# A change to a kernel

A Trainium2 kernel in raw Bass. Each change is traced through the code before it is run; then its result is given, and at the end why.

## The inputs

From the reference program:

~~~python
kernel_name = 'mk_decoder_postln_d2_seqx_r8_03e50f'
~~~

The reference program's inputs, by name, type and shape:

~~~text
x: float32 [128, 64, 128]
ctx_1024: float32 [128, 64, 128]
mask_Bx1xS2_if1: int32 [128, 1, 64]
L0_attn_Wq: float32 [128, 128]
L0_attn_Wk: float32 [128, 128]
L0_attn_Wv: float32 [256, 128]
L0_attn_Wg: float32 [256, 128]
L0_attn_Wgk1: float32 [32, 128]
L0_attn_Wgk2: float32 [128, 32]
L0_attn_bgk2: float32 [128]
L0_attn_Wout: float32 [128, 256]
L0_attn_rms_w: float32 [64]
L0_xattn_Wq: float32 [128, 128]
L0_xattn_bq: float32 [128]
L0_xattn_Wk: float32 [128, 128]
L0_xattn_bk: float32 [128]
L0_xattn_Wo: float32 [128, 128]
L0_xattn_bo: float32 [128]
L0_ffn_w_gate: float32 [512, 128]
L0_ffn_w_up: float32 [512, 128]
L0_ffn_w_down: float32 [128, 512]
L1_attn_W_attn: float32 [128, 384]
L1_attn_b_attn: float32 [384]
L1_attn_W_proj: float32 [128, 128]
L1_attn_b_proj: float32 [128]
L1_attn_temperature: float32 [1]
L1_xattn_Wq: float32 [128, 128]
L1_xattn_Wk: float32 [128, 128]
L1_xattn_Wv: float32 [128, 128]
L1_xattn_Wo: float32 [128, 128]
L1_ffn_base_w: float32 [128, 128]
L1_ffn_base_b: float32 [128]
L1_ffn_lora_A: float32 [128, 8]
L1_ffn_lora_B: float32 [8, 8, 128]
L1_ffn_router_w: float32 [8, 128]
L1_ffn_router_b: float32 [8]
~~~

## The kernel

This version passes the check below. Parts that the changes do not touch are left out, as marked.

~~~python
from contextlib import ExitStack
import numpy as np
import concourse.bass as bass
from concourse import mybir
SUBLAYERS = 6
NSEQ, SEQ, D = 128, 64, 128
P = 128
TILE = 2 * SEQ
NT = NSEQ * SEQ // TILE
G = 4
NG = NT // G
GW = G * TILE
H, HD = 16, 8
OH = H // 2
QH = H // 4
# ... lines 16 to 22 left out
LN_EPS = 1e-5
# ... lines 24 to 33 left out
X = mybir.AxisListType.X
# ... lines 35 to 84 left out
def back(g, p, t, k, groups=NG):
    over, t = (t - k) // G, (t - k) % G
    g, p = g + over, (p + over) % 2
    if not 0 <= g < groups:
        return None
    return g, p, t
class Part:
    def __init__(self, early=None, halves=(), lag=0, parts=2 * G, groups=NG, body=None, drain=None, prepare=None):
        self.early, self.halves, self.lag, self.parts = early, halves, lag, parts
        self.groups, self.body, self.drain, self.prepare = groups, body, drain, prepare or (lambda stage, g: None)
    def ahead(self, t):
        for n in range(t * self.parts // G, (t + 1) * self.parts // G):
            self.early(0, 0, n)
    def slot(self, n):
        for half in self.halves:
            half(n // G, n // G % 2, n % G)
# ... lines 101 to 108 left out
        before = slotted[i - 1] if i else None
        after = slotted[i + 1] if i + 1 < len(slotted) else mix
# ... lines 111 to 127 left out
    before = slotted[-1]
# ... lines 129 to 132 left out
class Counts:
# ... lines 134 to 136 left out
        self.last, self.base, self.adopted = {}, {}, {}
# ... lines 138 to 150 left out
    def await_tile(self, eng, name, g, t):
        self.wait(eng, name, g * G + (t + 1))
    def await_nth(self, eng, name, g, n, per):
        self.wait(eng, name, g * per + n)
# ... lines 155 to 157 left out
    def free_group(self, eng, name, g, per, turn=2):
        if not (isinstance(g, int) and g < turn):
            self.wait(eng, name, (g - turn) * per + per)
    def free_last(self, eng, name, g, t, k):
        if isinstance(g, int) and g * G + t < k:
            return
        self.wait(eng, name, g * G + (t + 1 - k))
# ... lines 165 to 182 left out
    b.dm, b.sm, b.sv, b.dm2, b.v1, b.v2, b.vv, b.shift = (
        sb(n, [P, G], F32) for n in ("dm", "sm", "sv", "dm2", "v1", "v2", "vv", "shift"))
    b.rstd = sb("rstd", [P, 2, G], F32)
    b.nshift = sb("nshift", [P, 2, G], F32)
NORM_SEMS = ("out_done", "h", "stats", "rstd", "norm")
NORM_OPS = 10
def vector_residual(nc, eng, sh, b, c, g, p, t, out_ps):
    c.await_tile(eng, "out_done", g, t)
    c.free_tile(eng, "norm", g, t)
    nc.vector.tensor_tensor(b.h[:, p, t, :], out_ps, tokens(sh, g, t, 1), ALU.add).then_inc(c["h"], 1)
    c.await_tile(eng, "h", g, t)
# ... lines 194 to 196 left out
def pool_moments(nc, eng, sh, b, c, g, p):
    st = b.stats[:, p, :, :]
    half = D // 2
    c.await_tile(eng, "stats", g, G - 1)
    nc.gpsimd.tensor_tensor(b.dm[:, :], st[:, :, 1], st[:, :, 4], ALU.subtract).then_inc(c["rstd"], 1)
    nc.gpsimd.tensor_tensor(b.sm[:, :], st[:, :, 1], st[:, :, 4], ALU.add).then_inc(c["rstd"], 1)
    nc.gpsimd.tensor_tensor(b.sv[:, :], st[:, :, 2], st[:, :, 5], ALU.add).then_inc(c["rstd"], 1)
    c.await_nth(eng, "rstd", g, 3, NORM_OPS)
    nc.gpsimd.tensor_tensor(b.dm2[:, :], b.dm[:, :], b.dm[:, :], ALU.mult).then_inc(c["rstd"], 1)
    nc.gpsimd.tensor_scalar(b.v1[:, :], b.sv[:, :], 1.0 / D, LN_EPS, ALU.mult, ALU.add).then_inc(c["rstd"], 1)
    c.await_nth(eng, "rstd", g, 4, NORM_OPS)
    nc.gpsimd.tensor_scalar(b.v2[:, :], b.dm2[:, :], half / 2.0 / D, 1.0, ALU.mult, ALU.mult).then_inc(c["rstd"], 1)
    c.await_nth(eng, "rstd", g, 6, NORM_OPS)
    nc.gpsimd.tensor_tensor(b.vv[:, :], b.v1[:, :], b.v2[:, :], ALU.add).then_inc(c["rstd"], 1)
    c.await_nth(eng, "rstd", g, 7, NORM_OPS)
    c.free_group(eng, "norm", g, G)
    nc.gpsimd.tensor_tensor(b.rstd[:, p, :], b.vv[:, :], sh.neg_half[:, :], ALU.pow).then_inc(c["rstd"], 1)
    c.await_nth(eng, "rstd", g, 8, NORM_OPS)
    nc.gpsimd.tensor_tensor(b.shift[:, :], b.sm[:, :], b.rstd[:, p, :], ALU.mult).then_inc(c["rstd"], 1)
    c.await_nth(eng, "rstd", g, 9, NORM_OPS)
    nc.gpsimd.tensor_scalar(b.nshift[:, p, :], b.shift[:, :], -0.5, 1.0, ALU.mult, ALU.mult).then_inc(c["rstd"], 1)
def scalar_normalise(nc, eng, sh, b, c, g, p, t):
    c.await_nth(eng, "rstd", g, NORM_OPS, NORM_OPS)
    nc.scalar.activation(tokens(sh, g, t, 1), b.h[:, p, t, :], ACT.Identity,
                         bias=b.nshift[:, p, t:t + 1], scale=b.rstd[:, p, t:t + 1]).then_inc(c["norm"], 1)
def quads(S):
    return S[:, :].rearrange("q (r n) -> q r n", n=512)[:, :, 0:QH * SEQ].rearrange("q r (j k) -> q r j k", k=SEQ)
def tensor_scores(nc, S, still, spread, start=True, stop=True):
# ... lines 225 to 231 left out
def pool_spread(nc, eng, c, spread, flat, heads):
    for j in range(QH):
        nc.gpsimd.tensor_scalar(spread[:, :, :, j, :].rearrange("q t s k -> q (t s) k"),
                                flat.rearrange("q (a k) -> q a k", k=SEQ), heads[:, j:j + 1], 1.0,
                                ALU.mult, ALU.mult).then_inc(c["spread"], 1)
def vector_softmax_in(nc, eng, c, S, mx, pe_in, g, t):
    pp = t % 2
    c.await_tile(eng, "scores", g, t)
    m = mx[:, pp, :].rearrange("q (r j) -> q r j", j=QH)
    nc.vector.tensor_reduce(m, quads(S), X, ALU.max).then_inc(c["mx"], 1)
    c.await_tile(eng, "mx", g, t)
    c.free_last(eng, "exp", g, t, 2)
    nc.vector.tensor_tensor(pe_in[:, pp, :].rearrange("q (r j k) -> q r j k", j=QH, k=SEQ), quads(S),
                            m.unsqueeze(3).to_broadcast([P, 4, QH, SEQ]), ALU.subtract).then_inc(c["sub"], 1)
# ... lines 246 to 248 left out
def attention_over_keys(nc, sh, ac, am, prev):
    with ExitStack() as ctx:
        b = Shared()
        def sb(name, shape, dt=F32):
            return ctx.enter_context(nc.sbuf_tensor(f"keys_{name}", shape, dt))
        def kept(name, shape, dt=F32):
            return sh.ctx.enter_context(nc.sbuf_tensor(f"keys_{name}", shape, dt, side="right"))
        def bank(name, n=1):
# ... lines 257 to 260 left out
        qscale = [kept(f"qscale_{kind}", [P, 1]) for kind in ("causal", "masked")]
# ... lines 262 to 273 left out
        kT, qT = sb("kT", [P, 2, GW]), sb("qT", [P, 2, GW])
        spread = sb("spread", [P, 2, G, 2, QH, SEQ])
        mx = sb("mx", [P, 2, H])
        pe_in = sb("pe_in", [P, 2, H * SEQ])
        pexp = sb("pexp", [P, 2, H * SEQ])
        pT = sb("pT", [P, 2, 8, P])
        rinv = sb("rinv", [P, 2, P])
        oT = sb("oT", [P, 2, P])
        assert nc.sbuf_base <= sh.early_end
        start_at(nc, ctx, "keys", sh.ffn_end)
        vz = sb("vz", [P, 2, G, 2, 4, 96])
        start_at(nc, ctx, "keys_f", max(nc.sbuf_base, sh.second_end))
        bias_left_f, bias_right_f = sb("bias_left_f", [P, TILE]), sb("bias_right_f", [P, H * SEQ])
        S = bank("S", 4)
# ... lines 288 to 304 left out
        c.last = {**{n: ("sub", 2 * NT) for n in range(4)}, 4: ("v", 4 * NG), 5: ("pT", 4 * NT),
                  6: ("h", 2 * NT), 7: ("h", 2 * NT)}
        stage.normed = lambda eng, g: eng.wait_ge(c["norm"], (g + 1) * G)
        @stage.on("sync")
        def _(sp):
            sp.wait_ge(c["prep"], PREP)
# ... lines 311 to 317 left out
                    c.free_tile(sp, "scores", g, G - 1)
# ... lines 319 to 322 left out
        def _(pool):
            def prepare(stage_, g):
                if stage_ == 2 and 4 <= g < 4 + 2 * G:
                    nc.gpsimd.memset(vz[:, (g - 4) // G, (g - 4) % G, :, :, :], 0.0).then_inc(c["zeros"], 1)
            def early(g, p, part):
# ... lines 328 to 333 left out
                    c.free_tile(pool, "scores", g, G - 1)
# ... lines 335 to 340 left out
            def slot(g, p, t):
# ... lines 342 to 345 left out
        def _(pe):
            def prepare(stage_, g):
                if stage_ == 0 and g == 0:
                    pe.wait_ge(c["weights"], NW)
                    pe.wait_ge(c["prep"], 2)
# ... lines 351 to 376 left out
            def early(g, p, part):
                causal = g < NG
                if g == 0 and part == 0:
                    pe.wait_ge(c["prep"], PREP)
# ... lines 381 to 388 left out
                if part == 6:
                    c.await_nth(pe, "qT", g, 1, 1)
# ... lines 391 to 398 left out
                    last.then_inc(c["v_done"], 1)
            def scores(g, p, t):
# ... lines 401 to 403 left out
                if t == 0:
                    c.await_nth(pe, "spread", g, QH, QH)
                    c.await_nth(pe, "qT", g, 1, 1)
# ... lines 407 to 422 left out
                last.then_inc(c["scores"], 1)
# ... lines 424 to 443 left out
            def turn(g, p, t, half):
                if g == 0 and t == 0 and half == 0:
                    prev.c.freed(pe, 5)
                if half == 0:
                    c.await_tile(pe, "exp", g, t)
# ... lines 449 to 456 left out
            def output(g, p, t):
                c.await_tile(pe, "oT", g, t)
# ... lines 459 to 474 left out
        def _(act):
# ... lines 476 to 484 left out
            def early(g, p, part):
                causal = g < NG
                if g == 0 and part == 0:
                    act.wait_ge(c["prep"], PREP)
# ... lines 489 to 493 left out
                if part == 4:
                    c.await_nth(act, "q_done", g, 1, 1)
                    c.free_tile(act, "scores", g, G - 1)
                    nc.scalar.activation(qT[:, p, :], E_[:, :], ACT.Identity, bias=bq[:, 0:1] if causal else 0.0,
                                         scale=qscale[0 if causal else 1][:, 0:1]).then_inc(c["qT"], 1)
                if part == 6:
                    c.await_nth(act, "v_done", g, 1, 1)
# ... lines 501 to 516 left out
            def second(g, p, t):
# ... lines 518 to 521 left out
                if n := back(g, p, t, 0, 2 * NG):
                    gg, _, tt = n
                    if gg == 0 and tt == 0:
                        nc.scalar.preload_act_table_set("exp_and_others")
                    c.await_tile(act, "sub", gg, tt)
                    c.free_last(act, "pT_done", 2 * gg, 2 * tt + 1, 4)
                    nc.scalar.activation(pexp[:, tt % 2, :], pe_in[:, tt % 2, :], ACT.Exp).then_inc(c["exp"], 1)
            return Part(early, (first, second), 7, groups=2 * NG)
        @stage.on("vector")
        def _(dve):
            def prepare(stage_, g):
                if stage_ == 0 and g == -1:
                    dve.wait_ge(c["weights"], NW)
                    nc.vector.memset(ones[:, :], 1.0).then_inc(c["rinv"], 1)
                    nc.vector.tensor_scalar(temp[:, :], temp[:, :], float(np.sqrt(8.0)), None, ALU.mult) \
                        .then_inc(c["rinv"], 1)
                    dve.wait_ge(c["rinv"], 2)
                    nc.vector.tensor_scalar(bv_all[:, :], ones[:, :], bv[:, 0:1], None, ALU.mult).then_inc(c["prep"], 1)
                    nc.vector.reciprocal(qscale[0][:, :], temp[:, :]).then_inc(c["prep"], 1)
                if stage_ == 0 and g == 0:
                    dve.wait_ge(c["bo"], 1)
                    nc.vector.tensor_tensor(bo[:, :], bo[:, :], OB[1][:, 2 * P:2 * P + D], ALU.add).then_inc(c["bo"], 1)
                if stage_ == 0 and g == 6:
                    nc.vector.tensor_copy(bias_left[:, :], bias_left_f[:, :]).then_inc(c["prep"], 1)
                    nc.vector.tensor_copy(bias_right[:, :], bias_right_f[:, :]).then_inc(c["prep"], 1)
                    dve.wait_ge(c["prep"], 2)
                    nc.vector.tensor_scalar(bq[:, :], bq[:, :], qscale[0][:, 0:1], None, ALU.mult).then_inc(c["prep"], 1)
                    nc.vector.memset(qscale[1][:, :], float(1 / np.sqrt(8.0))).then_inc(c["prep"], 1)
                    nc.vector.memset(mask_one[:, :], 1.0).then_inc(c["prep"], 1)
                    nc.vector.tensor_copy(mask_f[:, :], mask_i[:, :]).then_inc(c["prep"], 1)
                    dve.wait_ge(c["prep"], 8)
                    nc.vector.tensor_scalar(mask_b[:, :], mask_f[:, :], 0.0, NEG, ALU.is_equal, ALU.mult) \
                        .then_inc(c["prep"], 1)
            R0 = 2
            def weighted(g, p, t):
                o = OB[t % 2]
                c.await_tile(dve, "pv", g, t)
                c.free_last(dve, "oT", g, t, 2)
                nc.vector.reciprocal(rinv[:, t % 2, :], o[:, P:2 * P]).then_inc(c["rinv"], 1)
                dve.wait_ge(c["rinv"], g * G + (t + 1 + R0))
                c.free_last(dve, "out_done", g, t, 2)
                nc.vector.tensor_tensor(oT[:, t % 2, :], o[:, 0:P], rinv[:, t % 2, :], ALU.mult).then_inc(c["oT"], 1)
            def slot(g, p, t):
                if n := back(g, p, t, 3, 2 * NG):
                    weighted(*n)
                if n := back(g, p, t, 0, 2 * NG):
                    vector_softmax_in(nc, dve, c, S, mx, pe_in, n[0], n[2])
                if n := back(g, p, t, 3, 2 * NG):
                    gg, p2, tt = n
                    if tt == 0 and gg < NG:
                        c.await_nth(dve, "xr", gg, 1, 1)
                    vector_residual(nc, dve, sh, b, c, gg, p2, tt, OB[tt % 2][:, 2 * P:2 * P + D])
            return Part(lambda g, p, part: None, (lambda g, p, t: None, slot), 3, groups=2 * NG, prepare=prepare)
        return stage
# ... lines 576 to 581 stand in the diff
            return sh.ctx.enter_context(nc.sbuf_tensor(f"cross_{name}", shape, dt, side="right"))
        def bank(name, n=1):
            return ctx.enter_context(nc.psum_tensor(f"cross_{name}", [P, n * 512], F32))
        wq, wk, wo = (kept(n, [P, D]) for n in ("wq", "wk", "wo"))
        bq, bk, bo = kept("bq", [P, 1]), kept("bk", [P, 1]), kept("bo", [P, D])
        heads, qscale = kept("heads", [P, QH]), kept("qscale", [P, 1])
        cT = sh.cT
# ... lines 589 to 598 stand in the diff
        start_at(nc, ctx, "cross", sh.second_end)
        b.xT = sb("xT", [P, 2, GW])
        kT, qT = sb("kT", [P, 2, GW]), sb("qT", [P, 2, GW])
        vtok = sb("vtok", [P, 2, G, D])
        spread[0] = sb("spread0", [P, G, 2, QH, SEQ])
        S = bank("S", 4)
        E_ = bank("E")
        OB = bank("O", 2)
# ... lines 607 to 613 stand in the diff
                 (bq[:, :], a["bq"].rearrange("(n a) -> n a", a=1)), (bk[:, :], a["bk"].rearrange("(n a) -> n a", a=1)),
                 (bo[:, :], a["bo"].rearrange("(a n) -> a n", a=1).to_broadcast([P, D]))]
# ... lines 616 to 622 stand in the diff
            for g in range(NG):
                c.free_group(sp, "k_done", g, 1)
                sp.dma_start(cT[:, g % 2, :], a["ctx_T"][:, bass.ds(g * GW, GW)]).then_inc(c[f"ctx{g % 2}"], 16)
        @stage.on("gpsimd")
        def _(pool):
            def early(g, p, part):
                if g == 0 and part == 0:
                    pool.wait_ge(c["weights"], NW)
                if part == 2:
                    c.await_nth(pool, "qT", g, 1, 1)
                    c.free_tile(pool, "scores", g, G - 1)
                    pool_spread(nc, pool, c, spread[p][:, :, :, :, :], qT[:, p, :], heads)
                if part == 6:
                    x = tokens(sh, g).rearrange("q (t d) -> q t d", d=D)
                    c.await_nth(pool, "xT_done", g, 1, 1)
                    nc.gpsimd.tensor_tensor(x, x, bo[:, :].unsqueeze(1).to_broadcast([P, G, D]), ALU.add) \
                        .then_inc(c["xr"], 1)
            def scale_values(g, p, t):
                pp = t % 2
                c.await_tile(pool, "rinv", g, t)
# ... lines 643 to 646 left out
                c.free_last(pool, "pv", g, t, 2)
                nc.gpsimd.tensor_tensor(
                    vz[:, pp, :, :].rearrange("q r (j c) -> q (r j) c", c=40)[:, :, 0:HD],
                    vtok[:, p, t, :].rearrange("q (h c) -> q h c", c=HD),
                    rinv[:, pp, :].unsqueeze(2).to_broadcast([P, H, HD]), ALU.mult).then_inc(c["vz"], 1)
            def halve(g, p, t):
                if g == 0 and t == 0:
                    nc.gpsimd.memset(vz[:, :, :, :], 0.0).then_inc(c["zeros"], 1)
                if n := back(g, p, t, 2):
                    scale_values(*n)
                if n := back(g, p, t, 1):
# ... lines 658 to 666 stand in the diff
            return Part(early, (halve, rest), 3)
        @stage.on("tensor")
        def _(pe):
            def project(w, src, name):
                nc.tensor.matmul(E_[:, :], w[:, :], src, start=True, stop=True).then_inc(c[name], 1)
            def early(g, p, part):
                if g == 0 and part == 0:
                    pe.wait_ge(c["weights"], NW)
                    pe.wait_ge(c["prep"], PREP)
                    prev.c.freed(pe, 4)
                if part == 0:
                    c.free_group(pe, "v", g, 1, turn=1)
# ... lines 679 to 683 left out
                if part == 1:
                    c.await_nth(pe, "xT", g, 1, 1)
                    project(wq, b.xT[:, p, :], "q_done")
                if part == 3:
                    c.await_nth(pe, "qT", g, 1, 1)
                    pe.wait_ge(c[f"ctx{p}"], (g - p) * 8 + 16)
                    project(wk, cT[:, p, :], "k_done")
                if part == 5:
                    c.await_nth(pe, "kT", g, 1, 1)
                    for t in range(G):
                        last = nc.tensor.transpose(E_[:, t * TILE:(t + 1) * TILE], kT[:, p, t * TILE:(t + 1) * TILE],
                                                   sh.ident[:, :])
                    last.then_inc(c["v_done"], 1)
            def scores(g, p, t):
                if g == 0 and t == 0:
                    prev.c.freed(pe, 0, 1, 2, 3)
                if t == 0:
# ... lines 701 to 706 stand in the diff
                if g == 0 and t == 0:
                    prev.c.freed(pe, 5, 6)
                c.await_tile(pe, "vz", g, t)
                c.free_last(pe, "oT", g, t, 1)
                for j in range(QH):
                    for s in range(2):
                        rows = slice(s * SEQ, (s + 1) * SEQ)
                        for r in range(4):
                            last = nc.tensor.matmul(OB[32 * r:32 * r + 32, s * 512:s * 512 + SEQ],
                                                    vz[rows, t % 2, r, 32 * j:32 * j + 32],
                                                    pexp[rows, t, (4 * r + j) * SEQ:(4 * r + j + 1) * SEQ],
                                                    start=j == 0, stop=j == QH - 1)
                last.then_inc(c["pv"], 1)
            def output(g, p, t):
                if g == 0 and t == 0:
                    prev.c.freed(pe, 7)
                c.await_tile(pe, "oT", g, t)
                c.free_last(pe, "h", g, t, 1)
                nc.tensor.matmul(OUT[:, t * D:(t + 1) * D], oT[:, t % 2, :, :].rearrange("q s k -> q (s k)"), wo[:, :],
# ... lines 726 to 736 left out
        def _(act):
            def early(g, p, part):
                if g == 0 and part == 0:
                    act.wait_ge(c["prep"], PREP)
# ... lines 741 to 744 left out
                if part == 1:
                    c.await_nth(act, "q_done", g, 1, 1)
                    c.free_group(act, "spread", g, QH)
                    nc.scalar.activation(qT[:, p, :], E_[:, :], ACT.Identity, bias=bq[:, 0:1], scale=qscale[:, 0:1]) \
                        .then_inc(c["qT"], 1)
                if part == 3:
                    c.await_nth(act, "k_done", g, 1, 1)
                    c.free_tile(act, "scores", g, G - 1)
                    c.free_group(act, "v_done", g, 1)
                    nc.scalar.activation(kT[:, p, :], E_[:, :], ACT.Identity, bias=bk[:, 0:1]).then_inc(c["kT"], 1)
                if part == 5:
                    c.await_nth(act, "v_done", g, 1, 1)
                    c.free_tile(act, "vz", g, G - 1)
                    nc.scalar.activation(vtok[:, p, :, :].rearrange("q t d -> q (t d)"), E_[:, :], ACT.Copy) \
                        .then_inc(c["v"], 1)
            def first(g, p, t):
                if n := back(g, p, t, 3):
                    gg, _, tt = n
                    c.await_tile(act, "pv", gg, tt)
                    c.free_last(act, "out_done", gg, tt, 2)
                    nc.scalar.activation(oT[:, tt % 2, :, :],
                                         OB[:, :].rearrange("q (s n) -> q s n", n=512)[:, :, 0:SEQ], ACT.Copy) \
                        .then_inc(c["oT"], 1)
            def second(g, p, t):
                if n := back(g, p, t, 7):
# ... lines 770 to 799 stand in the diff
                        c.await_nth(dve, "xr", gg, 1, 1)
                    vector_residual(nc, dve, sh, b, c, gg, p2, tt, OUT[:, tt * D:(tt + 1) * D])
                if n := back(g, p, t, 1):
                    invert_sums(*n)
            return Part(lambda g, p, part: None, (lambda g, p, t: None, slot), 3, prepare=prepare)
        return stage
def live(g):
    return 0 <= g < NG
def gated_linear_attention(nc, sh, a):
    with ExitStack() as ctx:
        b = Shared()
        def sb(name, shape, dt=F32):
            return ctx.enter_context(nc.sbuf_tensor(f"gla_{name}", shape, dt))
        def bank(name, n=1):
# ... lines 814 to 820 left out
        bias, ones = sb("bias", [3, G, D], BF16), sb("ones", [3, P], BF16)
# ... lines 822 to 845 left out
        b.stats, b.mv = sb("stats", [P, 2, G, 6]), sb("mv", [P, 2, G, 2])
        b.ve, b.rstd, b.shift, b.nshift = (sb(n, [P, 2, G]) for n in ("ve", "rstd", "shift", "nshift"))
# ... lines 848 to 889 left out
        c.last = {**{n: ("at", 2 * NG * AT) for n in range(GH)}, 4: ("ex", NG * G), 5: ("yT", 2 * NG),
                  6: ("yT", 2 * NG), 7: ("h", 2 * NG)}
        stage.normed = lambda eng, g: eng.wait_ge(c["norm"], (g + 1) * G)
        @stage.on("gpsimd")
        def _(pool):
# ... lines 895 to 931 left out
            def norm_scales(g, p):
                c.await_nth(pool, "moments", g, G, G)
# ... lines 934 to 973 left out
            return Part(body=body, drain=drain)
        @stage.on("tensor")
        def _(pe):
# ... lines 977 to 998 left out
            def queries(g, p):
                c.await_nth(pe, "xT", g, 1, 1)
                free_pair(pe, "yT", g, 0, 1, 2)
                nc.tensor.matmul(EB[:, :], wq[:, :], b.xT[:, p, :], start=True, stop=True).then_inc(c["q_done"], 1)
            def keys(g, p):
                c.await_nth(pe, "qT", g, 1, 1)
# ... lines 1005 to 1139 left out
            return Part(body=body, drain=drain)
        @stage.on("scalar")
        def _(act):
# ... lines 1143 to 1150 left out
            def softplus(g):
# ... lines 1152 to 1155 left out
                nc.scalar.activation(ze[:, :], za[:, :], ACT.Exp, scale=-1.0).then_inc(c["ze"], 1)
                c.await_nth(act, "ze", g, 1, 1)
                nc.scalar.activation(zl[:, :], ze[:, :], ACT.Ln, bias=1.0).then_inc(c["zl"], 1)
            def queries(g, p):
                c.await_nth(act, "q_done", g, 1, 1)
                c.free_group(act, "gram", g, 2)
                nc.scalar.activation(qu[:, p, :, 0:SEQ], EB[:, :].rearrange("q (s k) -> q s k", k=SEQ), ACT.Copy) \
                    .then_inc(c["qT"], 1)
# ... lines 1164 to 1200 left out
            def inverse_roots(g):
# ... lines 1202 to 1204 left out
                nc.scalar.activation(r0[:, :], lns[:, :], ACT.Exp, scale=-0.5).then_inc(c["r_exp"], 1)
# ... lines 1206 to 1210 left out
            def normalise(g, p, t):
                c.await_nth(act, "rstd", g, 4, 4)
                nc.scalar.activation(tokens(sh, g, t, 1), b.h[:, p, t, :], ACT.Identity,
                                     bias=b.nshift[:, p, t:t + 1], scale=b.rstd[:, p, t:t + 1]).then_inc(c["norm"], 1)
# ... lines 1215 to 1275 left out
            return Part(body=body, drain=drain)
        @stage.on("vector")
        def _(dve):
# ... lines 1279 to 1281 left out
            nc.vector.tensor_scalar(wq[:, :], wq[:, :], float(GDK) ** -0.5, None, ALU.mult).then_inc(c["scaled"], 1)
            dve.wait_ge(c["split"], 1)
            nc.vector.tensor_tensor(rest1[:, :], b3[:, :], cut0[:, :], ALU.subtract).then_inc(c["split"], 1)
# ... lines 1285 to 1288 left out
            nc.vector.tensor_tensor(rest2[:, :], rest1[:, :], cut1[:, :], ALU.subtract).then_inc(c["split"], 1)
# ... lines 1290 to 1299 left out
            nc.vector.tensor_copy(bias[:, :, :], b3[:, :].unsqueeze(1).to_broadcast([3, G, D])).then_inc(c["split"], 1)
# ... lines 1301 to 1306 left out
            def upper(g, p, i):
                c.await_nth(dve, "ex", g, 2 * i + 2, G)
                c.await_nth(dve, "qT", g, 1, 1)
# ... lines 1310 to 1343 left out
            def mean_square(g, p):
                c.await_nth(dve, "ss", g, 2, 2)
                c.free_group(dve, "r", g, R, turn=1)
                nc.vector.tensor_scalar(sse[:, :], ss[:, p, :], 1.0 / GDV, LN_EPS, ALU.mult, ALU.add).then_inc(c["r"], 1)
            def refine_roots(g):
# ... lines 1349 to 1353 left out
                nc.vector.tensor_scalar(r3[:, :], r2[:, :], -0.5, 1.5, ALU.mult, ALU.add).then_inc(c["r"], 1)
# ... lines 1355 to 1375 left out
            def moments(g, p):
                c.await_nth(dve, "stats", g, G, G)
                c.free_group(dve, "rstd", g, 4)
                for t in range(G):
                    nc.vector.bn_aggr(b.mv[:, p, t, :], b.stats[:, p, t, :]).then_inc(c["moments"], 1)
# ... lines 1381 to 1419 left out
            return Part(body=body, drain=drain)
        return stage
def quantised_ffn(nc, sh, a, prev):
    with ExitStack() as ctx:
        b = Shared()
        def sb(name, shape, dt=F32):
            return ctx.enter_context(nc.sbuf_tensor(f"ffn_{name}", shape, dt))
        def kept(name, shape, dt=F32):
            return sh.ctx.enter_context(nc.sbuf_tensor(f"ffn_{name}", shape, dt, side="right"))
        def bank(name, dt=F32):
# ... lines 1430 to 1433 left out
        b.mv = sb("mv", [P, 2, G, 2])
        b.ve, b.rstd, b.shift, b.nshift = (sb(n, [P, 2, G]) for n in ("ve", "rstd", "shift", "nshift"))
# ... lines 1436 to 1468 left out
        c.last = {0: ("hh", NT), 1: ("hh", NT), 2: ("hh", NT), 3: ("hh", NT), 4: ("xqT", NG), 5: ("hqT", NT),
                  6: ("h", NT), 7: ("h", NT)}
        stage.normed = lambda eng, g: eng.wait_ge(c["norm"], g + 1)
        @stage.on("gpsimd")
        def _(pool):
            nc.gpsimd.memset(ones[:, :], 1.0).then_inc(c["ones"], 1)
            nc.gpsimd.memset(back_off[:, :], -HALF_OFFSET).then_inc(c["ones"], 1)
            def early(g, p, part):
                if g == 0 and part == 0:
                    pool.wait_ge(c["prep"], 1)
                if part == 0:
# ... lines 1480 to 1491 left out
                    nc.gpsimd.tensor_scalar(xr[:, p, :], xp[:, p, :], 1.0, ROUND_HALF, ALU.mult, ALU.add) \
# ... lines 1493 to 1498 left out
            def quantise_inner(g, p, t):
# ... lines 1500 to 1502 left out
                c.await_tile(pool, "hm", g, t)
                c.free_tile(pool, "inverse", g, t)
                nc.gpsimd.tensor_scalar(h3[:, p, s], hm[:, p, s], fl[:, p, s], 1 / 127.0, ALU.max, ALU.mult) \
                    .then_inc(c["hscale"], 1)
                c.await_tile(pool, "hscale", g, t)
                c.free_tile(pool, "h", g, t)
                nc.gpsimd.tensor_scalar(ho[:, p, s], h3[:, p, s], ud[:, p, s], 1.0, ALU.mult, ALU.mult) \
                    .then_inc(c["ho"], 1)
                c.await_tile(pool, "inverse", g, t)
                c.free_last(pool, "hqT_done", g, t, 2)
# ... lines 1513 to 1530 stand in the diff
                if (n := back(g, p, t, 3)) and n[2] == G - 1:
                    norm_scales(n[0], n[1])
            return Part(early, (slot,), 3, parts=G)
        @stage.on("tensor")
        def _(pe):
            def prepare(stage_, g):
                if stage_ == 0 and g == -1:
# ... lines 1538 to 1542 left out
            def early(g, p, part):
                if g == 0 and part == 0:
                    pe.wait_ge(c["prep"], 1)
                if g == 0 and part == 2:
                    prev.c.freed(pe, 4)
                if part == 2:
                    c.await_nth(pe, "xr", g, 1, 1)
                    c.free_group(pe, "xqT", g, 1, turn=1)
# ... lines 1551 to 1554 left out
            def slot(g, p, t):
                if n := back(g, p, t, 2):
                    gg, _, tt = n
                    if gg == 0 and tt == 0:
                        prev.c.freed(pe, 5, 6, 7)
                    c.await_tile(pe, "hr", gg, tt)
# ... lines 1561 to 1565 left out
                if n := back(g, p, t, 0):
                    gg, pp, tt = n
                    if gg == 0 and tt == 0:
                        prev.c.freed(pe, 0, 1, 2, 3)
                    c.await_nth(pe, "xqT", gg, 1, 1)
                    c.free_last(pe, "hh", gg, tt, 2)
                    x = xqT[:, pp, tt * TILE:(tt + 1) * TILE]
                    nc.tensor.matmul(GB[tt % 2][:, :], x, wi[0][:, :], start=True, stop=True).then_inc(c["gu"], 1)
                    nc.tensor.matmul(UB[tt % 2][:, :], x, wi[1][:, :], start=True, stop=True).then_inc(c["gu"], 1)
                if n := back(g, p, t, 2):
                    gg, _, tt = n
                    c.await_tile(pe, "hqT", gg, tt)
                    c.free_last(pe, "h", gg, tt, 2)
# ... lines 1579 to 1582 left out
            return Part(early, (slot,), 2, parts=G, prepare=prepare)
        @stage.on("scalar")
        def _(act):
            def early(g, p, part):
                if g == 0 and part == 0:
                    act.wait_ge(c["ones"], 2)
                if part == 2:
                    c.await_nth(act, "xqT_done", g, 1, 1)
                    c.free_group(act, "gu", g, 2 * G)
# ... lines 1592 to 1598 stand in the diff
                last.then_inc(c["norm"], 1)
            def slot(g, p, t):
                if n := back(g, p, t, 2):
                    gg, _, tt = n
                    c.await_tile(act, "hqT_done", gg, tt)
                    c.free_last(act, "out_done", gg, tt, 2)
                    nc.scalar.activation(hqT[:, tt % 2, :], HT[:, 0:INNER], ACT.Identity, bias=back_off[:, 0:1]) \
                        .then_inc(c["hqT"], 1)
                if n := back(g, p, t, 0):
                    gg, pp, tt = n
                    if gg == 0 and tt == 0:
                        nc.scalar.preload_act_table_set("silu_and_others")
                    if tt == 0:
                        c.await_nth(act, "gs", gg, 1, 1)
                    c.await_nth(act, "gu", 2 * gg, 2 * tt + 1, G)
                    c.free_last(act, "hh", gg, tt, 2)
                    nc.scalar.activation(sg[:, tt % 2, :], GB[tt % 2][:, :], ACT.Silu,
                                         scale=gs[:, pp, tt:tt + 1]).then_inc(c["sg"], 1)
                if (n := back(g, p, t, 4)) and n[2] == G - 1:
# ... lines 1618 to 1620 left out
        def _(dve):
            def prepare(stage_, g):
# ... lines 1623 to 1631 left out
                if stage_ == 0 and g == 4:
# ... lines 1633 to 1648 left out
                    last.then_inc(c["prep"], 1)
            def early(g, p, part):
# ... lines 1651 to 1663 left out
            def gate_up(g, p, t):
                c.await_tile(dve, "sg", g, t)
# ... lines 1666 to 1669 left out
            def largest(g, p, t):
                c.await_tile(dve, "hh", g, t)
                c.free_tile(dve, "hscale", g, t)
                nc.vector.tensor_reduce(hm[:, p, t:t + 1], hh[:, t % 2, :], X, ALU.max, apply_absolute_value=True) \
                    .then_inc(c["hm"], 1)
            def scale_inner(g, p, t):
                s = slice(t, t + 1)
                c.await_tile(dve, "hscale", g, t)
                c.free_tile(dve, "hr", g, t)
                nc.vector.reciprocal(hs[:, p, s], h3[:, p, s]).then_inc(c["inverse"], 1)
            def residual(g, p, t):
                c.await_tile(dve, "out_done", g, t)
                c.await_tile(dve, "ho", g, t)
                if t == 0:
                    c.free_group(dve, "norm", g, 1)
                nc.vector.scalar_tensor_tensor(b.h[:, p, t, :], OUT[t % 2][:, t * D:(t + 1) * D],
                                               ho[:, p, t:t + 1], tokens(sh, g, t, 1), ALU.mult, ALU.add) \
                    .then_inc(c["h"], 1)
            def stats(g, p, t):
                c.await_tile(dve, "h", g, t)
# ... lines 1690 to 1703 stand in the diff
                if cur:
# ... lines 1705 to 1711 stand in the diff
        b = Shared()
        def sb(name, shape, dt=F32):
            return ctx.enter_context(nc.sbuf_tensor(f"mix_{name}", shape, dt))
        def kept(name, shape, dt=F32):
            return sh.ctx.enter_context(nc.sbuf_tensor(f"mix_{name}", shape, dt, side="right"))
        def bank(name, n=1):
            return ctx.enter_context(nc.psum_tensor(f"mix_{name}", [P, n * 512], F32))
# ... lines 1719 to 1722 left out
        b.stats, b.mv = sb("stats", [P, 2, G, 6]), sb("mv", [P, 2, G, 2])
        b.ve, b.rstd, b.shift, b.nshift = (sb(n, [P, 2, G]) for n in ("ve", "rstd", "shift", "nshift"))
# ... lines 1725 to 1728 left out
        bias, ones = kept("bias", [3, 2, D], BF16), kept("ones", [3, P], BF16)
        small_bias = kept("small_bias", [3, G, W], BF16)
        mx, esum, rm = (sb(n, [P, G]) for n in ("mx", "esum", "rm"))
# ... lines 1732 to 1760 left out
        def _(pool):
            nc.gpsimd.memset(ones[:, :], 1.0).then_inc(c["zeros"], 1)
            nc.gpsimd.memset(small_bias[:, :, :], 0.0).then_inc(c["zeros"], 1)
            def norm_scales(g, p):
                c.await_nth(pool, "moments", g, G, G)
# ... lines 1766 to 1782 left out
        def _(pe):
# ... lines 1784 to 1845 left out
        def _(act):
# ... lines 1847 to 1850 left out
            def exponentials(g):
                c.await_nth(act, "lg", g, 1, 1)
                nc.scalar.activation(ee[:, :, :], lg[:, :, :], ACT.Exp).then_inc(c["ee"], 1)
# ... lines 1854 to 1858 left out
            def normalise(g, p):
                c.await_nth(act, "rstd", g, 4, 4)
                for t in range(G):
                    nc.scalar.activation(tokens(sh, g, t, 1), b.h[:, p, t, :], ACT.Identity,
                                         bias=b.nshift[:, p, t:t + 1], scale=b.rstd[:, p, t:t + 1]).then_inc(c["norm"], 1)
# ... lines 1864 to 1874 left out
        def _(dve):
            def prepare(stage_, g):
                if stage_ == 0 and g == 8:
# ... lines 1878 to 1881 left out
                    nc.vector.tensor_tensor(rest1[:, :], b3[:, :], cut0[:, :], ALU.subtract).then_inc(c["split"], 1)
# ... lines 1883 to 1885 left out
                    nc.vector.tensor_tensor(rest2[:, :], rest1[:, :], cut1[:, :], ALU.subtract).then_inc(c["split"], 1)
# ... lines 1887 to 1897 left out
                    nc.vector.tensor_copy(bias[:, :, :], b3[:, 0:D].unsqueeze(1).to_broadcast([3, 2, D])).then_inc(c["split"], 1)
                    nc.vector.tensor_copy(small_bias[:, :, 0:E], b3[:, D:].unsqueeze(1).to_broadcast([3, G, E])) \
                        .then_inc(c["split"], 1)
            def logits(g):
                c.await_nth(dve, "small", g, 1, 1)
                x = logits_of(g)[:, :, 0:E]
                nc.vector.tensor_reduce(mx[:, :], x, X, ALU.max).then_inc(c["mx"], 1)
                c.await_nth(dve, "mx", g, 1, 1)
                nc.vector.tensor_tensor(lg[:, :, :], x, mx[:, :].unsqueeze(2).to_broadcast([P, G, E]), ALU.subtract) \
                    .then_inc(c["lg"], 1)
            def gates(g, p):
                c.await_nth(dve, "ee", g, 1, 1)
                nc.vector.tensor_reduce(esum[:, :], ee[:, :, :], X, ALU.add).then_inc(c["route"], 1)
# ... lines 1911 to 1917 left out
                nc.vector.tensor_tensor(
                    outer[:, p, :, :].rearrange("q j (e r) -> q j e r", r=R),
                    logits_of(g)[:, :, E:].unsqueeze(2).to_broadcast([P, G, E, R]),
                    gt[:, :, :].unsqueeze(3).to_broadcast([P, G, E, R]), ALU.mult).then_inc(c["outer"], 1)
# ... lines 1922 to 1932 left out
            def moments(g, p):
                c.await_nth(dve, "stats", g, G, G)
                free(dve, "rstd", g, 4, 2)
                for t in range(G):
                    nc.vector.bn_aggr(b.mv[:, p, t, :], b.stats[:, p, t, :]).then_inc(c["moments"], 1)
# ... lines 1938 to 1948 left out
def decoder(nc, d, out):
    sh = Shared()
    sh.dram, sh.counts = d, []
    with ExitStack() as ctx:
# ... lines 1953 to 1968 left out
        w, bias = d["L1_attn_W_attn"], d["L1_attn_b_attn"]
# ... lines 1970 to 1983 left out
        with nc.Block() as block:
            @block.sync
            def _(sp):
# ... lines 1987 to 2006 left out
            def _(pool):
# ... lines 2008 to 2010 left out
            def _(pe):
                sequence([stage.programs["tensor"](pe) for stage in stages])
            @block.scalar
            def _(act):
                sequence([stage.programs["scalar"](act) for stage in stages])
            @block.vector
            def _(dve):
# ... lines 2018 to 2052 left out
~~~

## The check

Each version is built for the chip and then run in the instruction-level simulator with its race detector on. The run must end, and the outputs must be finite and agree with the reference within bounds. A version can fail by a data race, a semaphore race, a deadlock, NaN or inf, wrong values, a read of memory that it has not written, or a refusal by the build. The simulator fills memory that was never written with NaN and refuses most reads of bytes that still belong to an earlier tile.

## Change 1, to the kernel above

~~~diff
--- before.py
+++ after.py
@@ -576,6 +576,7 @@
 def attention_over_queries(nc, sh, a, prev):
     with ExitStack() as ctx:
         b = Shared()
+        LEFT = 3
         def sb(name, shape, dt=F32):
             return ctx.enter_context(nc.sbuf_tensor(f"cross_{name}", shape, dt))
         def kept(name, shape, dt=F32):
@@ -589,10 +590,10 @@
         norm_buffers(sb, b)
         spread = [None, sb("spread1", [P, G, 2, QH, SEQ])]
         vz = sb("vz", [P, 2, 4, 160])
-        mx = sb("mx", [P, 2, H])
-        pe_in = sb("pe_in", [P, 2, H * SEQ])
+        least = sb("least", [P, 2, H])
+        pe_in = sb("pe_in", [P, 2, LEFT, QH, SEQ])
         pexp = sb("pexp", [P, 4, H * SEQ])
-        pairs = sb("pairs", [P, 2, H * SEQ // 2])
+        pairs = sb("pairs", [P, 2, LEFT, QH, SEQ // 2])
         sums, rinv = sb("sums", [P, 2, H]), sb("rinv", [P, 2, H])
         oT = sb("oT", [P, 2, 2, SEQ])
         assert nc.sbuf_base <= sh.early_end
@@ -607,7 +608,7 @@
         OUT = bank("OUT")
         c = Counts(sh, nc, "cross")
         c.new(*NORM_SEMS, "weights", "zeros", "prep", "ctx0", "ctx1", "xr", "xT_done", "xT", "k_done", "kT",
-              "q_done", "qT", "spread", "v_done", "v", "scores", "mx", "sub", "exp", "paired", "sums", "rinv", "vz",
+              "q_done", "qT", "spread", "v_done", "v", "scores", "mx", "sub", "direct", "exp", "paired", "sums", "rinv", "vz",
               "pv", "oT")
         loads = [(wq[:, :], a["wq"]), (wk[:, :], a["wk"]), (wo[:, :], a["wo"]),
                  (heads[:, :], sh.dram["quad_heads"]),
@@ -616,7 +617,7 @@
         NW = 16 * len(loads)
         PREP, ZEROS = 2, 1
         stage = Stage(sh, c, loads)
-        c.last = {**{n: ("sub", NT) for n in range(4)}, 4: ("v", NG), 5: ("oT", NT), 6: ("oT", NT), 7: ("h", NT)}
+        c.last = {**{n: ("exp", NT) for n in range(4)}, 4: ("v", NG), 5: ("oT", NT), 6: ("oT", NT), 7: ("h", NT)}
         stage.normed = lambda eng, g: eng.wait_ge(c["norm"], (g + 1) * G)
         @stage.on("sync")
         def _(sp):
@@ -658,9 +659,9 @@
                     gg, _, tt = n
                     c.await_tile(pool, "exp", gg, tt)
                     c.free_last(pool, "sums", gg, tt, 2)
-                    ev = pexp[:, tt, :].rearrange("q (h f k) -> q h f k", h=H, f=2)
-                    nc.gpsimd.tensor_tensor(pairs[:, tt % 2, :].rearrange("q (h k) -> q h k", h=H),
-                                            ev[:, :, 0, :], ev[:, :, 1, :], ALU.add).then_inc(c["paired"], 1)
+                    ev = pexp[:, tt, :].rearrange("q (r j k) -> q r j k", r=4, j=QH)[:, 0:LEFT, :, :]
+                    nc.gpsimd.tensor_tensor(pairs[:, tt % 2, :, :, :], ev[:, :, :, 0:SEQ // 2], ev[:, :, :, SEQ // 2:],
+                                            ALU.add).then_inc(c["paired"], 1)
             def rest(g, p, t):
                 if (n := back(g, p, t, 3)) and n[2] == G - 1:
                     pool_moments(nc, pool, sh, b, c, n[0], n[1])
@@ -701,6 +702,7 @@
                     c.await_nth(pe, "spread", g, QH, QH)
                     c.await_nth(pe, "kT", g, 1, 1)
                 c.free_last(pe, "sub", g, t, 1)
+                c.free_last(pe, "direct", g, t, 1)
                 tensor_scores(nc, S, kT[:, p, t * TILE:(t + 1) * TILE], spread[p][:, t, :, :, :]) \
                     .then_inc(c["scores"], 1)
             def weigh(g, p, t):
@@ -770,30 +772,51 @@
                     scalar_normalise(nc, act, sh, b, c, *n)
                 if n := back(g, p, t, 0):
                     gg, _, tt = n
-                    c.await_tile(act, "sub", gg, tt)
+                    c.await_tile(act, "mx", gg, tt)
                     c.free_last(act, "pv", gg, tt, 4)
                     c.free_last(act, "paired", gg, tt, 4)
-                    nc.scalar.activation(pexp[:, tt, :], pe_in[:, tt % 2, :], ACT.Exp).then_inc(c["exp"], 1)
+                    c.free_last(act, "rinv", gg, tt, 2)
+                    for r in range(LEFT, 4):
+                        for j in range(QH):
+                            h = QH * r + j
+                            last = nc.scalar.activation(pexp[:, tt, h * SEQ:(h + 1) * SEQ], quads(S)[:, r, j, :], ACT.Exp,
+                                                        bias=least[:, tt % 2, h:h + 1], scale=-1.0,
+                                                        accum_out=sums[:, tt % 2, h:h + 1])
+                    last.then_inc(c["direct"], 1)
+                    c.await_tile(act, "sub", gg, tt)
+                    nc.scalar.activation(pexp[:, tt, :].rearrange("q (r j k) -> q r j k", r=4, j=QH)[:, 0:LEFT, :, :],
+                                         pe_in[:, tt % 2, :, :, :], ACT.Exp, scale=-1.0).then_inc(c["exp"], 1)
             return Part(early, (first, second), 7)
         @stage.on("vector")
         def _(dve):
             def prepare(stage_, g):
                 if stage_ == 0 and g == 6:
                     dve.wait_ge(c["weights"], NW)
-                    nc.vector.memset(qscale[:, :], float(1 / np.sqrt(8.0))).then_inc(c["prep"], 1)
+                    nc.vector.memset(qscale[:, :], float(-1 / np.sqrt(8.0))).then_inc(c["prep"], 1)
                     dve.wait_ge(c["prep"], 1)
                     nc.vector.tensor_scalar(bq[:, :], bq[:, :], qscale[:, 0:1], None, ALU.mult).then_inc(c["prep"], 1)
             def invert_sums(g, p, t):
                 pp = t % 2
                 c.await_tile(dve, "paired", g, t)
-                nc.vector.tensor_reduce(sums[:, pp, :], pairs[:, pp, :].rearrange("q (h k) -> q h k", h=H),
-                                        X, ALU.add).then_inc(c["sums"], 1)
+                nc.vector.tensor_reduce(sums[:, pp, :].rearrange("q (r j) -> q r j", j=QH)[:, 0:LEFT, :],
+                                        pairs[:, pp, :, :, :], X, ALU.add).then_inc(c["sums"], 1)
                 c.await_tile(dve, "sums", g, t)
+                c.await_tile(dve, "direct", g, t)
                 c.free_last(dve, "vz", g, t, 2)
                 nc.vector.reciprocal(rinv[:, pp, :], sums[:, pp, :]).then_inc(c["rinv"], 1)
             def slot(g, p, t):
                 if n := back(g, p, t, 0):
-                    vector_softmax_in(nc, dve, c, S, mx, pe_in, n[0], n[2])
+                    gg, _, tt = n
+                    pp = tt % 2
+                    c.await_tile(dve, "scores", gg, tt)
+                    c.free_last(dve, "direct", gg, tt, 2)
+                    m = least[:, pp, :].rearrange("q (r j) -> q r j", j=QH)
+                    nc.vector.tensor_reduce(m, quads(S), X, ALU.min).then_inc(c["mx"], 1)
+                    c.await_tile(dve, "mx", gg, tt)
+                    c.free_last(dve, "exp", gg, tt, 2)
+                    nc.vector.tensor_tensor(pe_in[:, pp, :, :, :], quads(S)[:, 0:LEFT, :, :],
+                                            m[:, 0:LEFT, :].unsqueeze(3).to_broadcast([P, LEFT, QH, SEQ]), ALU.subtract) \
+                        .then_inc(c["sub"], 1)
                 if n := back(g, p, t, 3):
                     gg, p2, tt = n
                     if tt == 0:
@@ -1513,18 +1536,9 @@
                 nc.gpsimd.tensor_scalar(hr[:, t % 2, :], hh[:, t % 2, :], hs[:, p, t:t + 1], ROUND_HALF,
                                         ALU.mult, ALU.add).then_inc(c["hr"], 1)
             def norm_scales(g, p):
-                c.await_nth(pool, "moments", g, G, G)
+                c.await_nth(pool, "rstd", g, 1, 3)
                 c.free_group(pool, "norm", g, 1)
-                nc.gpsimd.tensor_scalar(b.ve[:, p, :], b.mv[:, p, :, 1], 1.0, LN_EPS, ALU.mult, ALU.add) \
-                    .then_inc(c["rstd"], 1)
-                c.await_nth(pool, "rstd", g, 1, 4)
                 nc.gpsimd.tensor_tensor(b.rstd[:, p, :], b.ve[:, p, :], sh.neg_half[:, :], ALU.pow).then_inc(c["rstd"], 1)
-                c.await_nth(pool, "rstd", g, 2, 4)
-                nc.gpsimd.tensor_tensor(b.shift[:, p, :], b.mv[:, p, :, 0], b.rstd[:, p, :], ALU.mult) \
-                    .then_inc(c["rstd"], 1)
-                c.await_nth(pool, "rstd", g, 3, 4)
-                nc.gpsimd.tensor_scalar(b.nshift[:, p, :], b.shift[:, p, :], -1.0, 1.0, ALU.mult, ALU.mult) \
-                    .then_inc(c["rstd"], 1)
             def slot(g, p, t):
                 if n := back(g, p, t, 1):
                     quantise_inner(*n)
@@ -1592,7 +1606,7 @@
                     nc.scalar.activation(xqT[:, p, :], XT[:, 0:GW], ACT.Identity, bias=back_off[:, 0:1]) \
                         .then_inc(c["xqT"], 1)
             def normalise(g, p):
-                c.await_nth(act, "rstd", g, 4, 4)
+                c.await_nth(act, "rstd", g, 3, 3)
                 for t in range(G):
                     last = nc.scalar.activation(tokens(sh, g, t, 1), b.h[:, p, t, :], ACT.Identity,
                                                 bias=b.nshift[:, p, t:t + 1], scale=b.rstd[:, p, t:t + 1])
@@ -1690,14 +1704,22 @@
                 nc.vector.bn_stats(b.stats[:, p, t, :], b.h[:, p, t, :]).then_inc(c["stats"], 1)
             def moments(g, p):
                 c.await_tile(dve, "stats", g, G - 1)
-                c.free_group(dve, "rstd", g, 4)
+                c.free_group(dve, "rstd", g, 3)
                 for t in range(G):
                     nc.vector.bn_aggr(b.mv[:, p, t, :], b.stats[:, p, t, :]).then_inc(c["moments"], 1)
+                c.await_nth(dve, "moments", g, G, G)
+                nc.vector.tensor_scalar(b.ve[:, p, :], b.mv[:, p, :, 1], LN_EPS, None, ALU.add).then_inc(c["rstd"], 1)
+            def shift(g, p):
+                c.await_nth(dve, "rstd", g, 2, 3)
+                nc.vector.scalar_tensor_tensor(b.nshift[:, p, :], b.mv[:, p, :, 0], -1.0, b.rstd[:, p, :],
+                                               ALU.mult, ALU.mult).then_inc(c["rstd"], 1)
             def slot(g, p, t):
                 cur, out = back(g, p, t, 1), back(g, p, t, 3)
                 if cur:
                     gate_up(*cur)
                     largest(*cur)
+                if (n := back(g, p, t, 4)) and n[2] == G - 1:
+                    shift(n[0], n[1])
                 if out:
                     residual(*out)
                     stats(*out)
@@ -1705,7 +1727,7 @@
                     scale_inner(*cur)
                 if out and out[2] == G - 1:
                     moments(out[0], out[1])
-            return Part(early, (slot,), 3, parts=G, prepare=prepare)
+            return Part(early, (slot,), 4, parts=G, prepare=prepare)
         return stage
 def lora_mixture(nc, sh, a, prev):
     with ExitStack() as ctx:
~~~

### Trace

1. Hunks in order.
- `LEFT = 3` in `attention_over_queries`.
- Buffers: `mx` becomes `least` [P,2,16]; `pe_in` becomes [P,2,3,4,64]; `pairs` becomes [P,2,3,4,32].
- New semaphore `"direct"`.
- `c.last` for banks 0..3 (S) moves from `"sub"` to `"exp"`.
- Pool pairing reads only r = 0..2 of `pexp`.
- PE scores gain `free_last(pe, "direct", g, t, 1)`.
- ScalarE `second` waits on `"mx"`, then four Exp read `quads(S)[:, 3, j, :]` from PSUM with `bias=least`, `accum_out=sums`, inc `"direct"`; then Exp of `pe_in` for r = 0..2, inc `"exp"`.
- VectorE: `qscale` negated; `sums` reduce covers r = 0..2; wait on `"direct"`; min-reduce into `least`; subtract from S banks 0..2.
- FFN Pool `norm_scales` keeps only the pow; `"rstd"` goes from 4 to 3 per group.
- FFN ScalarE `normalise` waits `rstd` 3 of 3.
- FFN VectorE: `ve` in `moments`, new `shift`, lag 3 to 4.

2. Constants. NT = 128·64/128 = 64, G = 4, NG = 16, QH = 4. Tile index n = 4g + t. `await_tile` waits n+1; `free_last(k)` waits n+1−k and is skipped for n < k.

3. Arithmetic. `qT = E·qscale + bq`, and `bq` is multiplied by `qscale` in `prepare`, so both terms flip sign and q' = −q. If S is the product of `kT` and `spread`, S' = −s and min S' = −max s. VectorE path: `pe_in = S' − min`, Exp with `scale=-1.0` gives exp(s − max s). Direct path: exp(−S' + least) = exp(s − max s). Both agree. The body of `tensor_scores` is left out. Heads: direct h = 12..15 write `pexp` columns 768..1023 and `sums` columns 12..15; the other path writes columns 0..767 and `sums` 0..11. Halves 0:32 and 32:64 match the old `f=2` split. All 16 heads are covered before `weigh` and the reciprocal read them.

4. PSUM banks. `quads` splits S with n=512, so r is the bank. ScalarE reads bank 3 after `await_tile(act, "mx")`, that is after the min-reduce over all four banks has completed. The subtract running at the same time reads `quads(S)[:, 0:LEFT]`, banks 0..2. The Trainium skill (PSUM — Partial Sum Buffer) states that two engines reading one bank and quadrant collide while different banks run clean; 3 and 0..2 are different. Next tile: the reduce of n+1 waits `"scores"` n+2, and scores n+1 wait `sub ≥ n+1` and `direct ≥ n+1`. For n = 0: PE waits sub ≥ 1, direct ≥ 1 before overwriting S. For n = 62: both ≥ 63. `"direct"` sits on the last of the four reads only; the ScalarE queue is strict FIFO by that page, and the passing FFN `normalise` is not needed as support. No bank is shared.

5. Handover of S. `exp ≥ 64`: that activation follows the wait on `sub ≥ 64` and comes after the four direct reads of tile 63 in the same queue. Both last readers are covered.

6. `least`. Written by the reduce of n into slot n%2 after `free_last(dve, "direct", 2)`: n = 2 waits direct ≥ 1, the reads of tile 0. The subtract of n−2 is also a reader: `scores ≥ n+1` implies `sub ≥ n`. ScalarE reads it after `"mx"`. Ordered on both sides.

7. `sums` columns 12..15. Does the accumulator write of tile n overrun the reciprocal of n−2? `free_last(act, "rinv", 2)`: n = 2 waits rinv ≥ 1; n = 63 waits rinv ≥ 62. In this function `"rinv"` is incremented in the printed lines only by `invert_sums`; the offset R0 belongs to the keys stage. The reciprocal waits `direct ≥ n+1`, attached to the last activation. Columns 0..11: reduce n versus reciprocal n−2 carry no printed direct wait, but now `paired ≥ n+1` implies exp n, which follows the rinv ≥ n−1 wait. The bias, scale and accumulator output with a PSUM operand are allowed by the Trainium skill (ScalarE activation tables). Whether the accumulator restarts at each instruction, the Trainium skill does not say; each call names its own column.

8. `pexp` slot tt. The direct writes come after `free_last pv 4` and `free_last paired 4`, which stand above them. PE reads columns 768..1023 after `vz`, which follows `rinv`, which follows `direct`. The chain closes.

9. Deadlock in the attention? VectorE slot m: softmax(m), residual(m−3), invert(m−1). ScalarE slot m: `first` copies oT(m−3), normalise(m−7), direct(m) needing mx(m) and rinv(m−2), the latter issued in VectorE slot m−1. invert(m−1) needs direct(m−1) and paired(m−1), both from tile m−1 work. scores(m+1) needs direct(m), which needs pv(m−4); the old code already made sub(m) a condition of scores(m+1). The PE slot order is left out. Every new wait points to an equal or lower tile produced without a higher one, so the printed lines give no cycle.

10. FFN `"rstd"` with three increments from two engines. Order per group: `ve` (VectorE, 3g+1), pow (Pool, 3g+2), `shift` (VectorE, 3g+3). Can different increments meet one wait? `moments(g)` runs at slot 4g+6 (`back 3`, t = 3), `shift(g)` at 4g+7, `moments(g+1)` at 4g+10. g = 0: ve makes 1; Pool waits ≥ 1 and makes 2; `shift` waits ≥ 2, and no other increment can be issued because VectorE is held at that wait; it makes 3. ve(1) is issued after shift(0) on the same FIFO queue, with `await_nth moments` between, and makes 4; Pool waits ≥ 4. g = 15: 46, 47, 48; `normalise` waits 48. Each value has one source.

11. FFN data. `ve` reads `mv` after `await_nth(dve, "moments", g, G, G)`, which closes the same-engine read-after-write. `free_group rstd 3` at g = 2 waits 3: pow(0) and shift(0), the readers of `ve` and `mv` slot 0, are done. The removed Pool waits were `"moments"` and the `rstd` chain; `free_group(pool, "norm", g, 1)` stays, so pow(g) follows norm(g−2), and `nshift(g)` written after pow(g) inherits it. nshift = −mean·rstd as before. All operands are in SBUF from partition 0.

12. Schedule. `shift(15)` falls at slot 67 = 63+4, matched by lag 4. `shift(g)` needs pow(g) at Pool slot 4g+6, behind `quantise_inner(4g+5)`, which needs `hm`, `inverse` from VectorE slot 4g+6. ScalarE `normalise(g)` stands last in slot 4g+7, after the `sg(4g+6)` that VectorE slot 4g+7 needs. The interleaving of `early` parts in `sequence` is left out; the ScalarE part of `early` precedes slot work that `shift` does not wait on in the printed lines. SBUF use shrinks.

13. Weighing. No fault follows from the printed lines. The riskiest new access is the ScalarE read of S bank 3 beside the VectorE subtract and ahead of the next scores; it is closed by `quads(S)[:, 0:LEFT, :, :]` and `c.free_last(pe, "direct", g, t, 1)`. Open risks are the accumulator completion under one increment, the two-engine `"rstd"` count and the unseen scheduler. The forecast is a pass.

Verdict before the run: it passes the check (chance of passing: 69 in 100).

### Result

The version passed the check. It also gave the right result on a Trainium2 chip.

## Why change 1 passed

A near version failed with a data race:

~~~text
PsumBankConflict: PSUM bank conflict (core 0): Activation READ(cross_S) and the earlier DVE READ(cross_S) both use PSUM bank 0, partitions 0-31, and nothing orders them: the earlier instruction is DVE instruction #667 and engine Activation is only synchronized with DVE instructions through #666.
Prior Instruction I-27467 : DVE TensorTensor wait:S[cross_mx]>=1 out=[dt.float32@cross_pe_in_set:[[1536, 128], [1, 768]]] in=[dt.float32@cross_S_set:[[2048, 128], [512, 4], [1, 192]], dt.float32@cross_least_set:[[32, 128], [4, 4], [1, 3], [0, 64]]] op=AluOpType.subtract  update:S[cross_sub]++1
[cut]
~~~

From that version to this one (the hunks that bear on the fault; 5 others are left out):

~~~diff
--- before.py
+++ after.py
@@ -777,6 +777,6 @@
                     c.free_last(act, "paired", gg, tt, 4)
                     c.free_last(act, "rinv", gg, tt, 2)
-                    for r in range(4):
-                        for j in range(LEFT, QH):
+                    for r in range(LEFT, 4):
+                        for j in range(QH):
                             h = QH * r + j
                             last = nc.scalar.activation(pexp[:, tt, h * SEQ:(h + 1) * SEQ], quads(S)[:, r, j, :], ACT.Exp,
@@ -815,6 +815,6 @@
                     c.await_tile(dve, "mx", gg, tt)
                     c.free_last(dve, "exp", gg, tt, 2)
-                    nc.vector.tensor_tensor(pe_in[:, pp, :, :, :], quads(S)[:, :, 0:LEFT, :],
-                                            m[:, :, 0:LEFT].unsqueeze(3).to_broadcast([P, 4, LEFT, SEQ]), ALU.subtract) \
+                    nc.vector.tensor_tensor(pe_in[:, pp, :, :, :], quads(S)[:, 0:LEFT, :, :],
+                                            m[:, 0:LEFT, :].unsqueeze(3).to_broadcast([P, LEFT, QH, SEQ]), ALU.subtract) \
                         .then_inc(c["sub"], 1)
                 if n := back(g, p, t, 3):
~~~

The riskiest place is S, now read by two engines at once. ScalarE's direct Exp and VectorE's subtract both wait on `"mx"`, and neither waits on the other. The rule comes from the Trainium skill (PSUM — Partial Sum Buffer): two engines on one bank and quadrant collide, read against read and on disjoint columns too, while different banks run clean. The message applies the same rule.

`quads` cuts S with `n=512`, so r is the bank. With `LEFT` at 3, `for r in range(LEFT, 4)` keeps ScalarE in bank 3, and `quads(S)[:, 0:LEFT, :, :]` keeps the subtract in banks 0 to 2.

The near version split by j. Its subtract read `quads(S)[:, :, 0:LEFT, :]`, printed as `[512, 4], [1, 192]`: 192 columns in each of four banks. Its `for r in range(4)` with `for j in range(LEFT, QH)` began at r = 0, j = 3, columns 192 to 255 of bank 0. The message names that bank, the subtract I-27467 as DVE #667, and ScalarE synchronized only through #666, likely the min-reduce that increments `"mx"`.

The min-reduce still reads all four banks. `c.await_tile(act, "mx", gg, tt)` puts ScalarE after it, and `c.free_last(pe, "direct", g, t, 1)` holds the next scores, and so the next reduce, until ScalarE has read bank 3.

The trace in hindsight. Step 4 decided it: it read r as the bank and set bank 3 against banks 0 to 2, the split that the near version lacked. 

Step 3 rested on the left-out body of `tensor_scores`, step 9 on the left-out PE slot order, step 12 on `sequence` and on the `normalise` call, which is not printed. Steps 4 and 5 took a FIFO queue as completion order.

The right result on the chip settles, for these inputs, the sign flip and step 7's doubt about the accumulator. The simulator run ended with no deadlock and no semaphore race on the two-engine `"rstd"` count.

To carry over. When a change splits the reading of one PSUM tensor between ScalarE and VectorE with no wait between them, work out which index selects the bank and check that the split runs along it; disjoint columns of one bank and quadrant still collide, reads included.
